# A change to a kernel

A Trainium2 kernel in raw Bass. Each change is traced through the code before it is run; then its result is given, and at the end why.

## The inputs

From the reference program:

~~~python
kernel_name = 'mk_recurrent_d1_jaxref_r8_94d95e'
~~~

The reference program's inputs, by name, type and shape:

~~~text
L0_attn_x: float32 [4, 512, 256]
L0_attn_Wq: float32 [256, 2048]
L0_attn_Wk: float32 [256, 512]
L0_attn_Wv: float32 [256, 512]
L0_attn_Wo: float32 [2048, 256]
L0_ffn_gate_w: float32 [16, 256]
L0_ffn_w_gate_up: float32 [16, 256, 352]
L0_ffn_w_down: float32 [16, 176, 256]
L0_ffn_shared_gate_up: float32 [256, 704]
L0_ffn_shared_down: float32 [352, 256]
~~~

## The kernel

This version passes the check below. Parts that the changes do not touch are left out, as marked.

~~~python
from contextlib import ExitStack
import concourse.bass as bass
from concourse import mybir
F32 = mybir.dt.float32
F16 = mybir.dt.float16
BF16 = mybir.dt.bfloat16
U32 = mybir.dt.uint32
ACT = mybir.ActivationFunctionType
ALU = mybir.AluOpType
AX = mybir.AxisListType
P = 128
B, S, D = 4, 512, 256
KC = D // P
TOK = B * S
NT = TOK // P
QT = S // P
NH, NKV, DH = 16, 4, 128
GH = NH // NKV
NG = B * NKV
E_ROUTED, INTER, TOP_K = 16, 176, 2
E_SHARED = 2
HC = INTER // 2
GU = 2 * INTER
WG, WD = KC * GU, 2 * D
WE = WG + WD
SHARED_ROWS = [min(P, E_SHARED * INTER - c * P) for c in range(-(-E_SHARED * INTER // P))]
SHARED_WG = E_SHARED * WG
SHARED_W = SHARED_WG + len(SHARED_ROWS) * D
assert SHARED_W <= E_SHARED * WE and len(SHARED_ROWS) <= 4 and SHARED_ROWS[:-1] == [P] * (len(SHARED_ROWS) - 1)
R_TILES = (TOP_K * TOK + E_ROUTED * (P - 1)) // P
E_GROUPS = -(-R_TILES // 4)
DX = D + 2
SH_STEPS = E_SHARED * NT
SH_FIRST = 20
SH_TILES = SH_FIRST // E_SHARED
ROUTED_END = SH_FIRST + R_TILES
STEPS = SH_STEPS + R_TILES
FILLS = 4
FILL_TILES = -(-R_TILES // FILLS)
SKIP = R_TILES % E_SHARED
# ... lines 41 to 49 stand in the diff
SCORE_UNITS = [[(3, 0)], [(2, 0), (0, 384)], [(1, 0)]]
PT_UNITS = [[(0, 0)], [(1, 0), (3, 384)], [(2, 0)]]
PT_AT = {0: 0, 1: 512, 3: 896, 2: 1024}
PT_UNIT_COLS = [(0, 512), (512, 512), (1024, 256)]
P_AT = [0, 128, 384, 768]
PCOLS = 1280
ITEMS_PROLOGUE = ["q0", "k", "q1", "q2", "q3"]
ITEMS_FIRST = ["q0", "v", "x10", "q1", "x11", "x20", "k", "x21", "x30", "q2", "q3", "x31"]
ITEMS_LOGITS = ["q0", "v", "g0", "q1", "o0", "g1", "k", "o1", "g2", "q2", "o2", "q3", "o3", "g3"]
ITEMS_RANK = ["q0", "v", "rank", "q1", "o0", "k", "o1", "q2", "o2", "q3", "o3"]
ITEMS_TILE = ["q0", "v", "q1", "o0", "k", "o1", "q2", "o2", "q3", "o3", "tile"]
ITEMS_LOOP = ["q0", "v", "q1", "o0", "k", "o1", "q2", "o2", "q3", "o3"]
ITEMS_LAST = ["v", "o0", "o1", "o2", "o3"]
ITEMS_EPILOGUE = ["o0", "o1", "o2", "o3"]
X_AT = [["x10"], ["x11", "x20"], ["x21", "x30"], ["x31"]]
SCATTER_FROM, LOOP_FROM, LATE = 6, 7, NG - 2
assert 2 * (LATE - SCATTER_FROM) == NT
ROT = ["q0", "q1", "k", "q2", "q3"]
ROT_BUF = {"q0": 0, "q1": 1, "q2": 0, "k": 2, "q3": 1}
ROT_BUF_PROLOGUE = {**ROT_BUF, "q2": 2}
EARLY_ITEMS = [ITEMS_FIRST, ITEMS_LOGITS, ITEMS_LOOP, ITEMS_LOOP, ITEMS_RANK, ITEMS_LOOP, ITEMS_TILE]
WEIGHTS_AT = {(0, 1): 4, (0, 3): 5, (1, 1): 6, (1, 3): 7, (2, 1): 8, (3, 3): 9}
WEIGHTS_HI_AT = {(0, 0): 4, (0, 2): 5, (1, 0): 6, (1, 2): 7, (2, 0): 8, (3, 1): 9}
WEIGHTS_BY = [4, 6, 8, 9, 10, 10, 10]
class Round:
    def __init__(self, i, kind="loop"):
        self.i, self.kind = i, kind
        self.first, self.last, self.prologue = kind == "first", kind == "last", kind == "prologue"
        self.early = i if isinstance(i, int) and 0 <= i < LOOP_FROM else None
        self.late = kind == "late"
# ... lines 80 to 107 left out
class Step:
    def __init__(self, n, like):
        self.n, self.like = n, like
        self.gu = like < STEPS
        self.t = self.projects(1)
        self.y = self.projects(LAG)
        self.after = like - ROUTED_END - FIRST_PAIR if like >= ROUTED_END else -GROUPS
    def projects(self, back):
        m = self.like - back
        return 0 <= m < STEPS and (self.routed(back) or self.place(back) % E_SHARED == E_SHARED - 1)
    def layers(self, back):
        if self.routed(back):
            return self.n - (back + SH_FIRST - SH_TILES - 1)
        m = self.like - back
        return (m + 1) // E_SHARED if m < SH_FIRST else SH_TILES + R_TILES + (m + 1 - ROUTED_END) // E_SHARED
    def parity(self, back):
        m = self.like - back
        return (m - SH_FIRST + SH_TILES + 1 if self.routed(back) else self.layers(back)) % 2
    def routed(self, back=0):
        return SH_FIRST <= self.like - back < ROUTED_END
    def tile(self, back=0):
        if self.routed(back):
            return self.n - (back + SH_FIRST)
        return (self.n - back if self.like - back < SH_FIRST else self.n - (back + R_TILES)) // E_SHARED
    def place(self, back=0):
        m = self.like - back
        return m + SKIP if m >= ROUTED_END else m
    def pair(self, back):
        return self.place(back) % 4 - (E_SHARED - 1)
    def ring(self, of, back=0):
        return (self.like - back) % of
def ffn_steps(step):
    for n in range(STEPS):
        step(Step(n, n))
    for n in range(STEPS, STEPS + LAG):
        step(Step(n, n))
def build(nc, x, wq, wk, wv, wo, gate_t, w_gate_up, w_down, shared_gu, shared_down, rope, ident, mask, iota, tri, rows, digits, out):
    with ExitStack() as ctx:
# ... lines 146 to 149 left out
        ident_f = sb("ident_f", [P, P], F32)
# ... lines 151 to 159 left out
        row_id = sb("row_id", [P, TOP_K * NT + FILL_TILES], F32)
# ... lines 161 to 176 left out
        sel_both = sb("sel", [P, TOP_K, NT, E_ROUTED], F32)
        sel = [sel_both[:, n] for n in range(TOP_K)]
        sel_b = sb("sel_b", [P, NT * E_ROUTED], BF16)
        prob = sb("prob", [P, NT, E_ROUTED], F32)
        pick_both = sb("pick", [P, TOP_K, NT, E_ROUTED], F32)
        pick = [pick_both[:, n] for n in range(TOP_K)]
        zsum = sb("zsum", [P, NT], F32)
        weight = sb("weight", [P, TOP_K, NT], F32)
# ... lines 185 to 191 left out
        rows_out = compare[:, 0:TOP_K * DX].rearrange("p (n d) -> p n d", d=DX)
        rows_hi = rows_out[:, :, 0:D // 2].bitcast(F16)
        rows_lo = rows_out[:, :, D // 2:D].bitcast(BF16)
        slot_now = sb("slot_now", [P, TOP_K], U32)
        slot_to = sb("slot_to", [P, NT, TOP_K], F32)
        tags = sb("tags", [P, NT, TOP_K, 2], F32)
# ... lines 198 to 201 left out
        before = sb("before", [P, E_ROUTED], F32)
# ... lines 203 to 233 left out
        taken[0] = 0
        expert_at = carve(E_ROUTED * WE, F32)
        expert_s = [expert_at.bitcast(F16), expert_at.bitcast(BF16)]
        xT_from = taken[0]
        xT = [split(KC * P) for _ in range(4)]
        xT_all = [arena[:, xT_from + r * KC * P:xT_from + (r + 1) * KC * P].bitcast(BF16) for r in range(4)]
        ys = carve(4 * D, F32).rearrange("p (r d) -> p r d", r=4)
        sg = carve(2 * INTER, F32).rearrange("p (r n) -> p r n", r=2)
        hid = carve(4 * INTER, F32)
        hT = [w.rearrange("p (r n) -> p r n", r=4) for w in split(4 * 2 * P)]
        hT_flat = [w.rearrange("p r n -> p (r n)") for w in hT]
        AHEAD = early_free // WE
        ROT_FROM = rot_from // WE
        GATED = STEPS + LAG - ROUTED_END - FIRST_PAIR - 1
        assert GATED >= EARLY_GROUPS
        HI_STEPS = [5 * n // 3 for n in range(E_ROUTED - AHEAD)]
        assert HI_STEPS[-1] < SH_FIRST
        nmax = sb("nmax", [P, 2, QT], F32)
        waited = sb("waited", [P, 2, len(SCORE_UNITS)], F32)
        rsum = sb("rsum", [P, 2, QT], F32)
        rinv = sb("rinv", [P, 2, QT], F32)
        x_back = stage[:, 0:NT * D].rearrange("p (t d) -> p t d", d=D)
        back = expert_at[:, 0:NT * TOP_K * D].rearrange("p (t k d) -> p t k d", t=NT, k=TOP_K)
        xs_dram = nc.dram_tensor("xs_dram", (R_TILES * P, DX), F32).ap()
        ys_dram = nc.dram_tensor("ys_dram", ((TOP_K * NT + R_TILES) * P, D), F32).ap()
        bank = [ctx.enter_context(nc.psum_tensor(f"bank{n}", [P, 512], F32)) for n in range(8)]
        score_bank, pt_bank, o_bank, misc_bank = bank[0:3], bank[3:5], bank[5], bank[6:8]
        gu_bank, hT_bank, y_bank = bank[0:2], bank[2:4], bank[4:6]
# ... lines 262 to 267 stand in the diff
        w_hi, w_lo = sem("w_hi"), sem("w_lo")
        var_ready, rooted = sem("var_ready"), sem("rooted")
        gate_lo, scaled, xn_first, xn_ready, xnT_ps, xnT_hi, xnT_lo = sem("gate_lo"), sem("scaled"), sem("xn_first"), sem("xn_ready"), sem("xnT_ps"), sem("xnT_hi"), sem("xnT_lo")
        rt, topped, rt_shift, rt_exp, rt_sum = sem("rt"), sem("topped"), sem("rt_shift"), sem("rt_exp"), sem("rt_sum")
        indexed, picked, differ, selected, chosen, weighed, tagged = (
            sem("indexed"), sem("picked"), sem("differ"), sem("selected"), sem("chosen"), sem("weighed"), sem("tagged"))
        scanned, ranked, held_ready, over_ready, tiles_known, offset_ready, slotted, to_sum = (
            sem("scanned"), sem("ranked"), sem("held_ready"), sem("over_ready"), sem("tiles_known"), sem("offset_ready"), sem("slotted"), sem("to_sum"))
        copied, placed, rows_written = sem("copied"), sem("placed"), sem("rows_written")
        slots_ready, tile_known = sem("slots_ready"), sem("tile_known")
        rows_ready, rows_split, scattered, rows_known = sem("rows_ready"), sem("rows_split"), sem("scattered"), sem("rows_known")
        meta_in = sem("meta_in")
        scores, maxed, exped, inverted, normed = sem("scores"), sem("maxed"), sem("exped"), sem("inverted"), sem("normed")
        pt_ps, pt_hi, pt_lo = sem("pt_ps"), sem("pt_hi"), sem("pt_lo")
        pv, o_hi, o_lo = sem("pv"), sem("o_hi"), sem("o_lo")
        misc_ps, misc_free = sem("misc_ps"), sem("misc_free")
        rot_add, rot_hi, rot_lo, v_hi = sem("rot_add"), sem("rot_hi"), sem("rot_lo"), sem("v_hi")
        shared_in, shared_hi, shared_w = sem("shared_in"), sem("shared_hi"), sem("shared_w")
        expert_in = [sem(f"expert_in{n}") for n in range(ERING)]
        expert_hi, expert_low = sem("expert_hi"), sem("expert_low")
        xs_in = [sem(f"xs_in{n}") for n in range(4)]
        ys_out = [sem(f"ys_out{n}") for n in range(4)]
        ys_ready = sem("ys_ready")
        gu_ps, silued, hidden, hT_ps, hT_hi, hT_lo, down_ps, y_done = (
            sem("gu_ps"), sem("silued"), sem("hidden"), sem("hT_ps"), sem("hT_hi"), sem("hT_lo"), sem("down_ps"), sem("y_done"))
        back_in = [sem(f"back_in{n}") for n in range(GROUPS)]
        x_again, late_sum, late_out = sem("x_again"), sem("late_sum"), sem("late_out")
        pair_sum, ffn_sum, gate_act, gated, summed, stored = sem("pair_sum"), sem("ffn_sum"), sem("gate_act"), sem("gated"), sem("summed"), sem("stored")
        PASSES = ((0, 0), (0, 1), (1, 0))
        W_CHUNKS = ["k", "q0", "v", "q1", "q2", "o0", "q3", "o1", "o2", "o3"]
        N_CHUNKS = len(W_CHUNKS)
        W_FIRST = 4
        def w_split(n):
            name = W_CHUNKS[n]
            dst = {"k": wkv_s, "v": wkv_s, "q": wq_s, "o": wo_s}[name[0]]
            at = {"k": 0, "v": 1}[name] if len(name) == 1 else int(name[1])
            return [t[:, at * SCOLS:(at + 1) * SCOLS] for t in dst]
        def w_stage(n):
            return stage[:, n % NSTG * SCOLS:(n % NSTG + 1) * SCOLS]
        X_TILES = (slice(0, QT), slice(QT, 2 * QT), slice(2 * QT, NT))
        LN_TILES = (slice(0, QT), slice(QT, NT))
        SCATTERED = 16 * TOP_K * NT
        fill = s_sb[:, 0:FILL_TILES * DX].rearrange("p (t d) -> p t d", d=DX)
        def o_cols(rd, j):
            return bass.ds(((rd.i + (j < 0)) % 2) * (GH * S) + j % GH * S, S)
        SHARED_AT = (ERING - E_SHARED) * WE
        def shared_parts(half):
            middle, full = SHARED_W // 2, SHARED_W - D
            parts = ((P, 0, middle),) if half == 0 else ((P, middle, full), (SHARED_ROWS[-1], full, SHARED_W))
            return [(slice(0, rows_), slice(a, b), slice(SHARED_AT + a, SHARED_AT + b)) for rows_, a, b in parts]
        def expert_parts(e):
            st, at = e % ERING * WE, 2 * e * WE
            for rows_, a, b in ((slice(0, P), 0, WG), (slice(0, HC), WG, WE)):
                yield stage[rows_, st + a:st + b], expert_s[0][rows_, at + a:at + b], expert_s[1][rows_, at + WE + a:at + WE + b]
        TE = [P, NT, E_ROUTED]
        EM = [P, E_ROUTED, E_ROUTED]
# ... lines 324 to 333 stand in the diff
                return [(slice(0, HC), slice(at, at + 2 * P), slice(0, 2 * P))]
            at, full = st.pair(1) * 2 * P, (len(SHARED_ROWS) - 1) * P
            return [(slice(0, P), slice(at, at + full), slice(0, full)),
                    (slice(0, SHARED_ROWS[-1]), slice(at + full, at + full + P), slice(full, full + P))]
        block = ctx.enter_context(nc.Block())
        @block.sync
        def _(sp):
            x_t, x_at = x.rearrange("b (t p) d -> p (b t) d", p=P), x_sb.rearrange("p (t d) -> p t d", d=D)
            def load_weights(n):
                name = W_CHUNKS[n]
                if name[0] == "o":
                    host = wo[int(name[1]) * GH * DH:(int(name[1]) + 1) * GH * DH, :].rearrange("(h p) n -> p h n", p=P)
                else:
                    host = {"k": wk, "v": wv, "q": wq}[name[0]].rearrange("(c p) n -> p c n", p=P)
                    if name[0] == "q":
                        host = host[:, :, int(name[1]) * GH * DH:(int(name[1]) + 1) * GH * DH]
                if n >= NSTG:
                    sp.wait_ge(w_lo, n - NSTG + 1)
                sp.dma_start(w_stage(n).rearrange("p (c n) -> p c n", n=host.shape[2]), host).then_inc(stage_in[n % NSTG], 16)
            def load_x(g):
                sp.dma_start(x_at[:, X_TILES[g]], x_t[:, X_TILES[g]]).then_inc(x_in[g], 16)
            load_x(0)
            sp.dma_start(ident_f[:], ident).then_inc(ident_in, 16)
            load_weights(0)
            load_weights(1)
            load_x(1)
            load_x(2)
            sp.dma_start(tab[:], rope.rearrange("a p s -> p a s")).then_inc(tab_in, 16)
            for n in range(2, W_FIRST):
                load_weights(n)
            for dst, host in ((mask_f, mask), (tri_f, tri), (iota_f[:], iota), (row_id[:], rows), (digit[:], digits)):
                sp.dma_start(dst, host).then_inc(const_in, 16)
            for n in range(W_FIRST, N_CHUNKS):
                load_weights(n)
            sp.wait_ge(filled, 1)
            xs_tiles = xs_dram.rearrange("(t p) d -> p t d", p=P)
            for c in range(FILLS):
                n = min(FILL_TILES, R_TILES - c * FILL_TILES)
                sp.dma_start(xs_tiles[:, c * FILL_TILES:c * FILL_TILES + n], fill[:, 0:n]).then_inc(fill_out, 16)
            sp.wait_ge(w_lo, N_CHUNKS)
            for half in range(E_SHARED):
                for c in range(KC):
                    at = SHARED_AT + half * WG + c * GU
                    sp.dma_start(stage[:, at:at + GU].rearrange("p (w n) -> p w n", w=2),
# ... lines 378 to 380 left out
            sp.dma_start(stage[:, at:at + full * D].rearrange("p (c n) -> p c n", c=full),
                         shared_down[0:full * P, :].rearrange("(c p) n -> p c n", p=P)).then_inc(shared_in, 16)
            sp.dma_start(stage[0:SHARED_ROWS[-1], at + full * D:at + (full + 1) * D], shared_down[full * P:, :]).then_inc(shared_in, 16)
            for e in range(E_ROUTED):
                if e == ERING - E_SHARED:
                    sp.wait_ge(shared_w, 2)
                if e >= ERING:
                    sp.wait_ge(expert_low, e - ERING + 1)
                at = e % ERING * WE
                sp.dma_start(stage[:, at:at + WG].rearrange("p (c n) -> p c n", c=KC),
                             w_gate_up[e].rearrange("(c p) n -> p c n", p=P)).then_inc(expert_in[e % ERING], 16)
                sp.dma_start(stage[0:HC, at + WG:at + WE].rearrange("p (c n) -> p c n", c=2),
                             w_down[e].rearrange("(c p) n -> p c n", p=HC)).then_inc(expert_in[e % ERING], 16)
                if e == ERING - 1:
                    sp.wait_ge(scattered, SCATTERED)
                    sp.dma_start(meta[:], xs_tiles[:, :, D:DX]).then_inc(meta_in, 16)
            def load_rows(m, k):
                host = xs_dram[bass.ds(m * P, P), 0:D].bitcast(BF16)
                sp.dma_start_transpose(xT_all[k].rearrange("p (c t) -> p c t", t=P), host).then_inc(xs_in[k], 16)
            sp.wait_ge(misc_free, ATTENTION_ITEMS)
            for m in range(4):
                load_rows(m, m)
            for m in range(4, R_TILES):
                sp.wait_ge(gu_ps, SH_FIRST + m - 3)
                load_rows(m, m % 4)
            sp.wait_ge(expert_low, E_ROUTED)
            sp.dma_start(x_back, x_t).then_inc(x_again, 16)
            sp.wait_ge(down_ps, SH_TILES + R_TILES)
            for n in range(4):
                sp.wait_ge(ys_out[n], 16 * ((R_TILES + 3 - n) // 4))
            ys_t = ys_dram[0:TOP_K * TOK, :].rearrange("(t p k) d -> p t k d", p=P, k=TOP_K)
            for g in range(GROUPS):
# ... lines 413 to 426 stand in the diff
            pool.memset(ones_b[:], 1.0).then_inc(zeroed, 1)
            pool.memset(mask_b[:, 0:S - P], 0.0).then_inc(mask_zero, 1)
            def weights_lo(n):
                hi, lo = w_split(n)
                pool.wait_ge(w_hi, n + 1)
                pool.tensor_tensor(lo, w_stage(n), hi, ALU.subtract).then_inc(w_lo, 1)
            for n in range(W_FIRST - 1):
                weights_lo(n)
            def rotate_sum(name, item):
                buf = ROT_BUF[name]
                pool.wait_ge(misc_free, item)
                pool.tensor_tensor(rot_a[buf], rot_a[buf], rot_b[buf], ALU.add).then_inc(rot_add, 1)
            def rotate_lo(name, count, bufs=ROT_BUF):
                buf = bufs[name]
                dst = kT[1] if name == "k" else qT[1][:, int(name[1]) * S:(int(name[1]) + 1) * S]
                hi = kT[0] if name == "k" else qT[0][:, int(name[1]) * S:(int(name[1]) + 1) * S]
                pool.wait_ge(rot_hi, count)
                pool.tensor_tensor(dst, rot_a[buf], hi, ALU.subtract).then_inc(rot_lo, 1)
            def divide(h, par):
                pool.wait_ge(inverted, h + 1)
                for qt in range(QT):
                    pr = probs[par][:, P_AT[qt]:P_AT[qt] + (qt + 1) * P]
                    ins = pool.tensor_tensor(pr, pr, rinv[:, par, qt:qt + 1].to_broadcast([P, (qt + 1) * P]), ALU.mult)
                ins.then_inc(normed, 1)
            rotate_lo("q0", PROLOGUE.rot("q0"))
            rotate_lo("k", PROLOGUE.rot("k"))
            rotate_sum("q1", PROLOGUE.item("q1"))
            rotate_lo("q1", PROLOGUE.rot("q1"))
# ... lines 455 to 458 left out
            pool.tensor_copy(fill[:, :, D + 1], row_id[:, TOP_K * NT:TOP_K * NT + FILL_TILES]).then_inc(filled, 1)
# ... lines 460 to 469 left out
            def rows_low(t):
                token = xn[:, bass.ds(t * D, D)].rearrange("p (o d) -> p o d", o=1).to_broadcast([P, TOP_K, D])
                pool.tensor_tensor(rows_lo, token, rows_hi, ALU.subtract).then_inc(rows_split, 1)
            def scatter(halves=range(TOP_K)):
# ... lines 474 to 479 left out
            def choose():
# ... lines 481 to 483 left out
                for n in range(TOP_K):
# ... lines 485 to 489 left out
            def weigh():
                pool.wait_ge(rt_exp, 1)
                for n in range(TOP_K):
                    ins = pool.tensor_tensor(pick[n], sel[n], prob[:], ALU.mult)
# ... lines 494 to 499 left out
            def tag():
                pool.wait_ge(rt_sum, 2)
                for n in range(TOP_K):
                    pool.tensor_tensor(tags[:, :, n, 0], weight[:, n, :], zsum[:], ALU.mult)
# ... lines 504 to 506 left out
                pool.tensor_scalar(steps128[:], iota_f[:, 0:E_ROUTED], float(P), None, ALU.mult)
# ... lines 508 to 513 left out
            def slots():
# ... lines 515 to 517 left out
                pool.tensor_scalar(offset[:], offset[:], float(P), None, ALU.mult).then_inc(offset_ready, 1)
# ... lines 519 to 523 left out
                for n in range(TOP_K):
                    ins = pool.tensor_tensor(pick[n], sel[n], slot[:], ALU.mult)
                ins.then_inc(to_sum, 1)
            def ahead_of_division(rd, j):
                if j == 1 and rd.late:
                    shared_lo(0)
                if j == 3 and rd.late:
# ... lines 531 to 586 left out
            round_(Round(LATE, "late"))
# ... lines 588 to 595 left out
            def add_pair(g):
                t = ffn_rows(g)
                pool.wait_ge(back_in[g], 16)
                pool.tensor_tensor(back[:, t, 0, :], back[:, t, 0, :], back[:, t, 1, :], ALU.add).then_inc(pair_sum, 1)
            def add_x(g):
                s = s_sb[:, ffn_cols(g)].rearrange("p (t d) -> p t d", d=D)
                if g == 0:
                    pool.wait_ge(x_again, 16)
                pool.wait_ge(gated, g + 1)
                pool.tensor_tensor(s, s, x_back[:, ffn_rows(g), :], ALU.add).then_inc(summed, 1)
            for g in range(EARLY_GROUPS):
                add_pair(g)
            for g in range(EARLY_GROUPS):
                add_x(g)
        @block.scalar
        def _(act):
# ... lines 612 to 639 left out
            act.copy(ident_b[:], ident_f[:]).then_inc(const_cast, 1)
# ... lines 641 to 663 left out
            def set_out(t):
                act.wait_ge(tagged, 1)
                act.wait_ge(slots_ready, 1)
                if not isinstance(t, int) or t > 0:
                    act.wait_ge(scattered, t * (16 * TOP_K))
                act.copy(rows_hi, xn[:, bass.ds(t * D, D)].rearrange("p (o d) -> p o d", o=1).to_broadcast([P, TOP_K, D]))
# ... lines 670 to 702 left out
            def round_(rd):
                for j in range(GH - 1):
# ... lines 705 to 710 left out
                    if j == 0:
# ... lines 712 to 725 left out
                        if rd.late:
# ... lines 727 to 741 left out
                    if rd.late and j == 1:
# ... lines 743 to 766 left out
            round_(Round(LATE, "late"))
# ... lines 768 to 771 left out
            def step(st):
                n = st.n
                if st.gu:
                    act.wait_ge(gu_ps, n + 1)
                    act.activation(sg[:, st.ring(2), :], gu_bank[st.ring(2)][:, 0:INTER], ACT.Silu).then_inc(silued, 1)
                if st.t:
                    act.wait_ge(hT_ps, st.layers(1))
                    for rows_, to, at in hidden_parts(st):
                        ins = act.copy(hT_flat[0][rows_, to], hT_bank[st.parity(1)][rows_, at])
                    ins.then_inc(hT_hi, 1)
                if st.y and st.routed(LAG):
                    m = st.tile(LAG)
                    act.wait_ge(down_ps, st.layers(LAG))
                    if st.like - LAG - SH_FIRST >= 4:
                        act.wait_ge(ys_out[st.ring(4, LAG)], stored_rows(st))
                    act.activation(ys[:, st.ring(4, LAG), :], y_bank[st.parity(LAG)][:, 0:D], ACT.Copy,
                                   scale=meta[:, bass.ds(m, 1), 0]).then_inc(ys_ready, 1)
                if st.like == SH_FIRST - 2:
                    act.wait_ge(meta_in, 16)
                    act.copy(row_u[:], meta[:, :, 1]).then_inc(rows_known, 1)
                if st.like in HI_STEPS:
                    expert_hi_part(HI_STEPS.index(st.like) + AHEAD)
                if 0 <= st.after - 1 < EARLY_GROUPS:
                    gate(st.after - 1)
            def gate(g):
                if g < EARLY_GROUPS:
                    act.wait_ge(ffn_sum, g + 1)
                    if g > 0:
                        act.wait_ge(gated, g)
# ... lines 801 to 813 stand in the diff
            chain = [0]
            def then(ins):
                chain[0] += 1
                ins.then_inc(rt, 1)
                dve.wait_ge(rt, chain[0])
            dve.wait_ge(const_cast, 1)
            dve.tensor_tensor(gate_s[1][:], gate_f[:].rearrange("p c e -> p (c e)"), gate_s[0][:], ALU.subtract).then_inc(gate_lo, 1)
            def statistics(g):
                dve.wait_ge(x_in[g], 16)
                for t in range(NT)[X_TILES[g]]:
                    ins = dve.bn_stats(stats[:, t, :], x_sb[:, t * D:(t + 1) * D])
                then(ins)
            def variances(g):
                for t in range(NT)[LN_TILES[g]]:
                    ins = dve.bn_aggr(mv[:, t, :], stats[:, t, :])
                then(ins)
                dve.tensor_scalar(var[:, LN_TILES[g]], mv[:, LN_TILES[g], 1], EPS, None, ALU.add).then_inc(var_ready, 1)
            def invert_roots(g):
                t = LN_TILES[g]
                v, r, inv = var[:, t], root[:, t], rstd[:, t]
                dve.wait_ge(rooted, g + 1)
                then(dve.reciprocal(inv, r))
                then(dve.tensor_tensor(r, inv, inv, ALU.mult))
                then(dve.tensor_tensor(r, r, v, ALU.mult))
                then(dve.tensor_scalar(r, r, -0.5, 1.5, ALU.mult, ALU.add))
                then(dve.tensor_tensor(inv, inv, r, ALU.mult))
            def normalise_first():
                for t in range(QT):
                    dve.tensor_scalar(xn_t[:, t, :], x_sb[:, t * D:(t + 1) * D], mv[:, t, 0:1], rstd[:, t:t + 1],
                                      ALU.subtract, ALU.mult).then_inc(xn_first, 1)
            def shifts():
                t = LN_TILES[1]
                then(dve.tensor_tensor(shift[:, t], mv[:, t, 0], rstd[:, t], ALU.mult))
                dve.tensor_scalar(shift[:, t], shift[:, t], -1.0, None, ALU.mult).then_inc(scaled, 1)
# ... lines 848 to 880 left out
            def sum_weights():
                dve.wait_ge(weighed, 1)
                for n in range(TOP_K):
# ... lines 884 to 896 left out
            def place(part):
                if part == 0:
                    dve.wait_ge(over_ready, 1)
                    dve.tensor_scalar(over, over, 0.0, None, ALU.is_gt).then_inc(placed, 1)
                if part == 1:
                    dve.wait_ge(placed, 1)
                    dve.tensor_reduce(tiles[:], over, AX.X, ALU.add).then_inc(placed, 1)
                if part == 2:
                    dve.wait_ge(placed, 2)
                    dve.tensor_tensor_scan(tiles_to[:], tiles[:], tiles[:], 0.0, ALU.add, ALU.max).then_inc(tiles_known, 1)
                if part == 3:
                    dve.wait_ge(to_sum, 1)
                    for n in range(TOP_K):
                        ins = dve.tensor_reduce(slot_to[:, :, n], pick[n], AX.X, ALU.add)
                    ins.then_inc(slots_ready, 1)
            def tile_experts(part):
                if part == 0:
# ... lines 914 to 916 left out
                if part == 1:
                    dve.wait_ge(placed, 3)
                    dve.tensor_reduce(tile_e[:], before[:], AX.X, ALU.add).then_inc(placed, 1)
                if part == 2:
# ... lines 921 to 925 left out
            def rotate_products(name, item, bank_n, freed, inverted_head=None, bufs=ROT_BUF):
# ... lines 927 to 931 left out
                dve.tensor_tensor(rot_a[buf], ps[:], tab[:, cos, :], ALU.mult)
# ... lines 933 to 935 left out
                dve.tensor_tensor(rot_b[buf][0:half, :], ps[half:DH, :], tab[half:DH, sin, :], ALU.mult)
                dve.tensor_tensor(rot_b[buf][half:DH, :], ps[0:half, :], tab[0:half, sin, :], ALU.mult).then_inc(misc_free, 1)
# ... lines 938 to 1072 left out
                rope("q3", None if rd.last else (rd.head(GH), 0))
                probs_lo(rd.head(3), 3, (2,))
                if rd.first:
                    x_items_lo(rd, X_AT[3])
                else:
                    add_projection(rd, 3)
                if rd.early == 1:
                    logits(rd, 3)
                if rd.early == 6:
                    tile_groups(rd)
            round_(Round(0, "first"))
            for n in range(1, LOOP_FROM):
                round_(Round(n, "pair" if n == SCATTER_FROM else "loop"))
            with dve.Fori(LOOP_FROM, LATE) as i:
                round_(Round(i, "pair"))
            round_(Round(LATE, "late"))
            round_(Round(NG - 1, "last"))
            output_lo(EPILOGUE, -1)
            for q in range(QT):
                add_projection(EPILOGUE, q)
            def add_shared(g):
                t = ffn_rows(g)
                y = y_sb[:, ffn_cols(g)].rearrange("p (t d) -> p t d", d=D)
                dve.wait_ge(y_done, (g + 1) * BACK)
                dve.wait_ge(pair_sum, g + 1)
                dve.tensor_tensor(y, y, back[:, t, 0, :], ALU.add).then_inc(ffn_sum, 1)
            def multiply(g):
                s = s_sb[:, ffn_cols(g)]
# ... lines 1101 to 1107 stand in the diff
                dve.wait_ge(gated, g + 1)
                dve.tensor_tensor(s, s, x_back[:, ffn_rows(g), :], ALU.add).then_inc(late_out, 1)
            def end_parts(n):
                if 0 <= n < EARLY_GROUPS:
                    add_shared(n)
                if 0 <= n - 2 < EARLY_GROUPS:
                    multiply(n - 2)
            def step(st):
                n = st.n
                if st.gu:
                    dve.wait_ge(silued, n + 1)
                    dve.tensor_tensor(hid[:, st.place() % 4 * INTER:(st.place() % 4 + 1) * INTER], gu_bank[st.ring(2)][:, INTER:GU], sg[:, st.ring(2), :], ALU.mult).then_inc(hidden, 1)
                if st.t:
                    dve.wait_ge(hT_hi, st.layers(1))
                    for rows_, to, at in hidden_parts(st):
                        ins = dve.tensor_tensor(hT_flat[1][rows_, to], hT_bank[st.parity(1)][rows_, at], hT_flat[0][rows_, to], ALU.subtract)
                    ins.then_inc(hT_lo, 1)
                if st.y and st.like - LAG < SH_FIRST:
                    d = st.tile(LAG)
                    dve.wait_ge(rows_split, d + 1)
                    dve.wait_ge(down_ps, st.layers(LAG))
                    dve.tensor_copy(y_sb[:, d * D:(d + 1) * D], y_bank[st.parity(LAG)][:, 0:D]).then_inc(y_done, 1)
# ... lines 1130 to 1139 stand in the diff
                for q in range(QT):
                    ins = pe.transpose(ps[:, q * P:(q + 1) * P], xn_t[:, b * QT + q, c * P:(c + 1) * P], ident_f[:])
                return ins
            def transpose_x_items(rd, items):
                for name in items:
                    b, c = int(name[1]), int(name[2])
                    pe.wait_ge(xn_ready, b)
                    pe.wait_ge(misc_free, rd.item(name) - 2)
                    transpose_xn(b, c, misc_bank[rd.bank(name)]).then_inc(misc_ps, 1)
            pe.wait_ge(ident_in, 16)
            for q in range(QT):
                pe.wait_ge(xn_first, q + 1)
                for c in range(KC):
                    ins = pe.transpose(xnT_bank[c][:, q * P:(q + 1) * P], xn_t[:, q, c * P:(c + 1) * P], ident_f[:])
                    if q == QT - 1:
                        ins.then_inc(xnT_ps, 1)
            def router(rd, b):
                pe.wait_ge(gate_lo, 1)
                pe.wait_ge(misc_free, rd.item(f"g{b}") - 2)
                ps = misc_bank[rd.bank(f"g{b}")]
                for q in range(QT):
                    at = b * S + q * P
                    for c in range(KC):
                        for n, (a, m) in enumerate(PASSES):
                            ins = pe.matmul(ps[:, q * E_ROUTED:(q + 1) * E_ROUTED], xnT[a][:, c * TOK + at:c * TOK + at + P],
                                            gate_s[m][:, c * E_ROUTED:(c + 1) * E_ROUTED],
                                            start=(c == 0 and n == 0), stop=(c == KC - 1 and n == 2))
                ins.then_inc(misc_ps, 1)
# ... lines 1168 to 1180 left out
            def project(rd, name):
# ... lines 1182 to 1190 left out
                for c in range(KC):
                    for n, (a, m) in enumerate(PASSES):
# ... lines 1193 to 1195 left out
            def project_values(rd):
# ... lines 1197 to 1202 left out
                for q in range(QT):
                    for c in range(KC):
                        for n, (a, m) in enumerate(PASSES):
# ... lines 1206 to 1209 left out
            def score(h, j, queries, keys, reuse):
# ... lines 1211 to 1213 left out
                for u, unit in enumerate(SCORE_UNITS):
                    if reuse:
                        pe.wait_ge(exped, h * 3 + u - 2)
                    for qt, col in unit:
                        n_k = (qt + 1) * P
                        for n, (a, m) in enumerate(PASSES):
# ... lines 1220 to 1222 left out
            def transpose_probs(h, j, units, first):
                for u in units:
# ... lines 1225 to 1228 left out
                    for kt, col in PT_UNITS[u]:
                        for qt in range(kt, QT):
                            ins = pe.transpose(pt_bank[(3 * j + u) % 2][:, col + (qt - kt) * P:col + (qt - kt + 1) * P],
                                               probs[j % 2][:, P_AT[qt] + kt * P:P_AT[qt] + (kt + 1) * P], ident_f[:])
                    ins.then_inc(pt_ps, 1)
            def weigh_values(rd, j):
# ... lines 1235 to 1239 left out
                for kt in (0, 1, 3, 2):
# ... lines 1241 to 1243 left out
                    for n, (a, m) in enumerate(PASSES):
# ... lines 1245 to 1247 left out
            def project_out(rd, q):
# ... lines 1249 to 1253 left out
                for j in range(GH):
                    if rd is EPILOGUE and j == GH - 1:
                        pe.wait_ge(o_lo, rd.i * GH)
                    for n, (a, m) in enumerate(PASSES):
# ... lines 1258 to 1322 left out
            round_(Round(LATE, "late"))
# ... lines 1324 to 1328 left out
            def load_experts(st):
                experts[0] = pe.value_load(group_u[0:1, bass.ds(st.tile() // GROUP, 1)], min_val=0, max_val=E_ROUTED ** (GROUP + LAG) - 1)
            def weights(st, back=0):
                if st.routed(back):
                    k = st.ring(GROUP, back)
                    before = st.routed(st.ring(GROUP)) and k > st.ring(GROUP)
                    e = experts[0] // E_ROUTED ** (k + LAG - (GROUP if before else 0)) % E_ROUTED
                    return [w[:, bass.ds(e * (2 * WE) + n * WE, WE)] for n, w in enumerate(expert_s)]
                return shared_s
            def step(st):
                n = st.n
                if st.like == SH_FIRST:
# ... lines 1341 to 1343 left out
                if st.gu:
                    gu = gu_bank[st.ring(2)][:, 0:GU]
                    if st.like == 0:
                        pe.wait_ge(shared_w, 2)
                    if st.like >= 2:
                        pe.wait_ge(hidden, n - 1)
                    if st.routed():
                        if st.like == SH_FIRST:
                            pe.wait_ge(expert_low, E_ROUTED)
                        pe.wait_ge(xs_in[st.ring(4)], (st.tile() - st.ring(4)) * 4 + 16)
                        tokens, chunk = xT[st.ring(4)], P
                    else:
                        tokens, chunk = [w[:, st.tile() * P:TOK + (st.tile() + 1) * P] for w in xnT], TOK
                    w, half = weights(st), 0 if st.routed() else st.place() % E_SHARED
                    for c in range(KC):
                        for p, (a, b) in enumerate(PASSES):
                            ins = pe.matmul(gu, tokens[a][:, c * chunk:c * chunk + P], w[b][:, half * WG + c * GU:half * WG + (c + 1) * GU],
                                            start=(c == 0 and p == 0), stop=(c == KC - 1 and p == 2))
                    ins.then_inc(gu_ps, 1)
                if st.t:
                    pe.wait_ge(hidden, n)
                    if st.like > 2 * E_SHARED:
                        pe.wait_ge(hT_lo, st.layers(1) - 2)
                    at = (st.ring(4, 1) if st.routed(1) else st.pair(1)) * INTER
                    for c, rows_ in enumerate((HC, HC) if st.routed(1) else SHARED_ROWS):
                        ins = pe.transpose(hT_bank[st.parity(1)][0:rows_, c * P:(c + 1) * P], hid[:, at:at + rows_], ident_f[:])
                        at += rows_
                    ins.then_inc(hT_ps, 1)
                if st.y:
                    w = weights(st, LAG)
                    if st.routed(LAG) and not st.routed(LAG + 2):
                        pe.wait_ge(y_done, SH_TILES - 1 + st.like - LAG - SH_FIRST)
                    elif st.routed(LAG):
                        pe.wait_ge(ys_ready, st.tile(LAG) - 1)
                    elif st.like - LAG >= ROUTED_END:
                        if st.tile(LAG) < SH_TILES + 2 * BACK:
                            pe.wait_ge(ys_ready, R_TILES - 1 + (st.tile(LAG) - SH_TILES) // BACK)
                    elif st.tile(LAG) >= 2:
                        pe.wait_ge(y_done, st.tile(LAG) - 1)
                    late = st.like - LAG >= ROUTED_END
                    joins = late and st.tile(LAG) % BACK > 0
                    y = late_cols(st.tile(LAG)) if late else y_bank[st.parity(LAG)][:, 0:D]
                    at = (st.ring(4, LAG) if st.routed(LAG) else st.pair(LAG)) * 2 * P
                    chunks, down = ((HC, HC), WG) if st.routed(LAG) else (SHARED_ROWS, SHARED_WG)
                    pe.wait_ge(hT_hi, st.layers(LAG))
                    for p, (a, b) in enumerate(PASSES):
                        if p == 2:
                            pe.wait_ge(hT_lo, st.layers(LAG))
                        for c, rows_ in enumerate(chunks):
                            ins = pe.matmul(y, hT_flat[a][0:rows_, at + c * P:at + (c + 1) * P],
                                            w[b][0:rows_, down + c * D:down + (c + 1) * D],
                                            start=(c == 0 and p == 0 and not joins), stop=(c == len(chunks) - 1 and p == 2 and not late))
# ... lines 1396 to 1409 stand in the diff
    import numpy as np
    import concourse.bacc as bacc
    from concourse.bass_utils import run_bass_kernel_spmd
    pos = np.arange(S, dtype=np.float32)
    half = DH // 2
    inv_freq = (1.0 / 10000.0 ** (np.arange(half, dtype=np.float32) / np.float32(half))).astype(np.float32)
    freqs = np.outer(pos, inv_freq).astype(np.float32)
    cos = np.cos(np.concatenate([freqs, freqs], -1)).astype(np.float64)
    sin = np.sin(np.concatenate([freqs, freqs], -1)).astype(np.float64)
    scale = (pos.astype(np.float64) + 32.0) / 64.0
    xs = np.stack([np.repeat(scale[:, None], half, 1), np.repeat(1.0 / scale[:, None], half, 1)], -1).reshape(S, DH)
    sgn = np.concatenate([-np.ones(half), np.ones(half)])
    qs, ks = xs / np.sqrt(DH), 1.0 / xs
    tables = [cos * qs, np.roll(sin * sgn * qs, -half, 1), cos * ks, np.roll(sin * sgn * ks, -half, 1)]
    rope = np.ascontiguousarray(np.stack([t.T for t in tables]).astype(np.float32))
    token = np.arange(NT)[None, None] * P + np.arange(P)[:, None, None]
    rows = (TOP_K * token + np.arange(TOP_K)[None, :, None]).reshape(P, TOP_K * NT)
    empty = TOP_K * TOK + np.arange(FILL_TILES)[None] * P + np.arange(P)[:, None]
    rows = np.concatenate([rows, empty], 1).astype(np.float32)
    tile, group = np.arange(P)[:, None], np.arange(E_GROUPS)[None]
    place = tile - GROUP * group + LAG
    digits = np.where((place >= 0) & (place < GROUP + LAG) & (tile < R_TILES), float(E_ROUTED) ** np.clip(place, 0, GROUP + LAG - 1), 0.0)
    arrays = {
        "x": inputs["L0_attn_x"], "wq": inputs["L0_attn_Wq"], "wk": inputs["L0_attn_Wk"], "wv": inputs["L0_attn_Wv"],
        "wo": inputs["L0_attn_Wo"], "gate_t": np.asarray(inputs["L0_ffn_gate_w"]).T, "w_gate_up": inputs["L0_ffn_w_gate_up"],
        "w_down": inputs["L0_ffn_w_down"], "shared_gu": inputs["L0_ffn_shared_gate_up"], "shared_down": inputs["L0_ffn_shared_down"],
        "rope": rope, "ident": np.eye(P, dtype=np.float32),
        "mask": np.where(np.tril(np.ones((P, P), bool)), 0.0, -1e30).astype(np.float32),
# ... lines 1438 to 1442 left out
    aps = [nc.dram_tensor(n, a.shape, mybir.dt.from_np(a.dtype), kind="ExternalInput").ap() for n, a in arrays.items()]
    aps.append(nc.dram_tensor("out", (B, S, D), F32, kind="ExternalOutput").ap())
    build(nc, *aps)
    return run_bass_kernel_spmd(nc, [arrays], core_ids=[0]).results[0]["out"]
~~~

## The check

Each version is built for the chip and then run in the instruction-level simulator with its race detector on. The run must end, and the outputs must be finite and agree with the reference within bounds. A version can fail by a data race, a semaphore race, a deadlock, NaN or inf, wrong values, a read of memory that it has not written, or a refusal by the build. The simulator fills memory that was never written with NaN and refuses most reads of bytes that still belong to an earlier tile.

## Change 1, to the kernel above

~~~diff
--- before.py
+++ after.py
@@ -41,9 +41,11 @@
 GROUP = 4
 BACK = 2
 GROUPS = NT // BACK
-FIRST_PAIR = 6
+FIRST_PAIR = 7
 EARLY_GROUPS = SH_TILES // BACK
 assert SH_TILES % BACK == 0
+PARTS = [slice(g * BACK, (g + 1) * BACK) for g in range(GROUPS - 1)] + [slice(t, t + 1) for t in range(NT - BACK, NT)]
+EARLY_PARTS = EARLY_GROUPS
 LAG = 2
 assert E_ROUTED ** (GROUP + LAG) <= 2 ** 24
 EPS = 1e-5
@@ -262,6 +264,9 @@
         xnT_bank = bank[6:8]
         late_bank = [y_bank[(SH_TILES + R_TILES + 1) % 2], y_bank[(SH_TILES + R_TILES) % 2], bank[6]]
         gate_bank = [bank[7]] * EARLY_GROUPS + late_bank
+        def gate_cols(part):
+            t = PARTS[part]
+            return gate_bank[t.start // BACK][:, t.start % BACK * D:(t.start % BACK + t.stop - t.start) * D]
         x_in, ident_in, const_in, tab_in, gate_in = [sem("x_in0"), sem("x_in1"), sem("x_in2")], sem("ident_in"), sem("const_in"), sem("tab_in"), sem("gate_in")
         stage_in = [sem(f"stage_in{n}") for n in range(NSTG)]
         const_cast, zeroed, filled, fill_out, mask_zero = sem("const_cast"), sem("zeroed"), sem("filled"), sem("fill_out"), sem("mask_zero")
@@ -324,10 +329,10 @@
         over = compare[:, 0:E_ROUTED * E_ROUTED].rearrange("p (e m) -> p e m", m=E_ROUTED)
         def over_t(ap):
             return ap.rearrange("p (o e) -> p o e", o=1).to_broadcast(TE)
-        def ffn_cols(g):
-            return slice(g * BACK * D, (g + 1) * BACK * D)
-        def ffn_rows(g):
-            return slice(g * BACK, (g + 1) * BACK)
+        def ffn_cols(part):
+            return slice(PARTS[part].start * D, PARTS[part].stop * D)
+        def ffn_rows(part):
+            return PARTS[part]
         def hidden_parts(st):
             if st.routed(1):
                 at = st.ring(4, 1) * 2 * P
@@ -413,14 +418,13 @@
                 t = slice(g * BACK, (g + 1) * BACK)
                 sp.dma_start(back[:, t], ys_t[:, t]).then_inc(back_in[g], 16)
             out_t = out.rearrange("b (t p) d -> p (b t) d", p=P)
-            for g in range(GROUPS):
+            for g, t in enumerate(PARTS):
                 if g < EARLY_GROUPS:
                     sp.wait_ge(summed, g + 1)
                 else:
                     sp.wait_ge(late_out, g - EARLY_GROUPS + 1)
-                t = slice(g * BACK, (g + 1) * BACK)
                 sp.dma_start(out_t[:, t], s_sb[:, t.start * D:t.stop * D].rearrange("p (t d) -> p t d", d=D)).then_inc(stored, 16)
-            sp.wait_ge(stored, 16 * GROUPS)
+            sp.wait_ge(stored, 16 * len(PARTS))
         @block.gpsimd
         def _(pool):
             pool.memset(s_sb[:], 0.0).then_inc(zeroed, 1)
@@ -801,13 +805,13 @@
                     y = y_sb[:, ffn_cols(g)]
                 else:
                     act.wait_ge(late_sum, g - EARLY_GROUPS + 1)
-                    y = gate_bank[g][:]
-                act.activation(gate_bank[g][:], y, ACT.Silu).then_inc(gate_act, 1)
+                    y = gate_cols(g)
+                act.activation(gate_cols(g), y, ACT.Silu).then_inc(gate_act, 1)
             def stored_rows(st):
                 m = st.tile(LAG)
                 return (m - st.ring(4, LAG)) * 4
             ffn_steps(step)
-            for g in range(EARLY_GROUPS, GROUPS):
+            for g in range(EARLY_GROUPS, len(PARTS)):
                 gate(g)
         @block.vector
         def _(dve):
@@ -1101,7 +1105,7 @@
                 if g == 0:
                     dve.wait_ge(misc_free, ATTENTION_ITEMS)
                 dve.wait_ge(gate_act, g + 1)
-                dve.tensor_tensor(s, gate_bank[g][:], s, ALU.mult).then_inc(gated, 1)
+                dve.tensor_tensor(s, gate_cols(g), s, ALU.mult).then_inc(gated, 1)
             def add_x(g):
                 s = s_sb[:, ffn_cols(g)].rearrange("p (t d) -> p t d", d=D)
                 dve.wait_ge(x_again, 16)
@@ -1130,10 +1134,12 @@
                 end_parts(st.after)
             ffn_steps(step)
             multiply(EARLY_GROUPS)
-            for g in range(EARLY_GROUPS + 1, GROUPS):
+            multiply(EARLY_GROUPS + 1)
+            add_x(EARLY_GROUPS)
+            add_x(EARLY_GROUPS + 1)
+            for g in range(EARLY_GROUPS + 2, len(PARTS)):
                 multiply(g)
-                add_x(g - 1)
-            add_x(GROUPS - 1)
+                add_x(g)
         @block.tensor
         def _(pe):
             def transpose_xn(b, c, ps):
@@ -1396,14 +1402,16 @@
                     ins.then_inc(down_ps, 1)
                 if STEPS - 1 <= st.like:
                     add_routed(EARLY_GROUPS + st.like - STEPS + 1)
+                if st.like == STEPS + LAG - 1:
+                    add_routed(len(PARTS) - 1)
             def late_cols(t):
                 g = t // BACK
                 return gate_bank[g][:, t % BACK * D:(t % BACK + 1) * D]
             def add_routed(g):
-                pe.wait_ge(back_in[g], 16)
+                pe.wait_ge(back_in[PARTS[g].start // BACK], 16)
                 for k in range(TOP_K):
-                    ins = pe.matmul(gate_bank[g][:].rearrange("p (t d) -> p t d", d=D), ident_f[:], back[:, ffn_rows(g), k, :],
-                                    start=False, stop=(k == TOP_K - 1))
+                    ins = pe.matmul(gate_cols(g).rearrange("p (t d) -> p t d", d=D), ident_f[:], back[:, ffn_rows(g), k, :],
+                                    start=False, stop=(k == TOP_K - 1 and PARTS[g].stop % BACK == 0))
                 ins.then_inc(late_sum, 1)
             ffn_steps(step)
 def kernel(**inputs):
~~~

### Trace

1. The diff, hunk by hunk.
 - Constants: `FIRST_PAIR` 6 to 7; new `PARTS`, `EARLY_PARTS`.
 - `gate_cols(part)`: a column range inside `gate_bank`, banks 4, 5, 6, 7.
 - `ffn_cols`, `ffn_rows`: indexed through `PARTS`.
 - Sync tail: output stores per part; waits on `summed`, `late_out`, `stored`.
 - Scalar `gate`: Silu in place on `gate_cols(g)`; late loop to `len(PARTS)`.
 - Vector `multiply`: reads `gate_cols(g)`; tail order of `multiply` and `add_x` changed.
 - Tensor: an extra `add_routed(len(PARTS) - 1)`; `back_in` index, output columns and `stop` changed.

2. Constants. R_TILES = 6128 // 128 = 47, SH_TILES = 10, ROUTED_END = 67, STEPS = 79, GROUPS = 8, EARLY_GROUPS = 5. `PARTS` has seven two-tile slices, 0:2 to 12:14, then 14:15 and 15:16, nine in all. GATED = 79 + 2 - 67 - 7 - 1 = 6, so `assert GATED >= EARLY_GROUPS` holds.

3. Does the later `FIRST_PAIR` drop an early group? `st.after` is `like - 74`, and `like` ends at 80, so it ends at 6. `add_shared(n)` runs at after 0 to 4, scalar `gate(after - 1)` at after 1 to 5, `multiply(n - 2)` at after 2 to 6. All five groups run before the tail.

4. Could that shift deadlock? `gate(g)` and `multiply(g-1)` both fall at after = g+1. Scalar waits `gated >= g` at the end of its step, after the `silued` and `hT_hi` increments that Vector needs to reach `end_parts` in the same step. `multiply(g)` comes one step later and waits `gate_act >= g+1`. No cycle appears.

5. Bank map. `late_bank[0]` is `y_bank[58 % 2]`, bank 4; `late_bank[1]` is `y_bank[57 % 2]`, bank 5; the third is bank 6. So part 5 fills bank 4, part 6 bank 5, part 7 has bank 6 columns 0:256 (14 // 2 = 7, 14 % 2 = 0), part 8 has bank 6 columns 256:512. Shapes agree: part 7's matmul output is [128, 1, 256], and its moving operand `back[:, 14:15, k, :]` is the same. Bounds are good.

6. Stores and counts. Sync waits `late_out` 1, 2, 3, 4 for parts 5 to 8. Vector issues `add_x(5)`, `add_x(6)`, then `multiply(7)`, `add_x(7)`, `multiply(8)`, `add_x(8)`, so the increments arrive in part order. `add_x(g)` waits `gated >= g+1`, which its own earlier multiply supplies. Nine stores give 144 = `16 * len(PARTS)`. `back_in[PARTS[g].start // BACK]` reads index 7 for both last parts, within the eight semaphores. These close.

7. Accumulation on bank 6. Tile 14 is projected at like = 78 ((78 - 49) // 2 = 14) with `start` true; its bits are cleared over the bank. Tile 15 comes at like = 80 with `joins` true, so it overwrites clear columns 256:512. After that, in the same step, `add_routed(7)` (5 + 80 - 79 + 1 = 7) accumulates on columns 0:256 and `add_routed(8)` on 256:512, all `start=False`. Parts 5 and 6 go at like 78 and 79, after tiles 11 and 13 are finished at like 72 and 76. The sums are arithmetically right. Part 7 stops at 15, odd, so its second matmul has `stop` False; part 8 sets it. The Trainium skill says `last_mm` has no observable effect on hardware.

8. Now bank sharing in time. Part 7's last matmul carries `ins.then_inc(late_sum, 1)`, bringing `late_sum` to 3. Scalar's `gate(7)` waits `late_sum >= 7 - 5 + 1 = 3`, then reads and writes `gate_cols(7)` in bank 6. Is Tensor away from bank 6 by then? Its next instructions are those of `add_routed(8)`: `back_in[7]` has already been waited on at full count, so the wait passes at once, and two matmuls write bank 6 columns 256:512 on all partitions. Nothing waits for `gate_act` in between.

9. Do disjoint columns make that safe? The Trainium skill's PSUM page states that two different engines on one bank and 32-partition quadrant at the same time raise a collision even when they touch disjoint columns, and that a semaphore guard must go by bank and quadrant. Both accesses cover all 128 partitions of bank 6, so the pair is an unordered bank conflict. If Scalar has finished `gate(6)`, its start at `late_sum` 3 falls directly onto Tensor's part-8 matmuls.

10. A second pair. `gate(8)` waits only `late_sum >= 4`; the `gated` wait in `gate` sits under `if g < EARLY_GROUPS`. Vector's `multiply(7)` waits `gate_act >= 8` and reads bank 6 columns 0:256. Scalar's `gate(8)` may be accessing bank 6 columns 256:512 then, since `gate(7)` releases Vector and `gate(8)` follows it on the same queue. Early groups, all in bank 7, are ordered by `act.wait_ge(gated, g)`; parts 7 and 8 have no counterpart. In the version before, each late group had a whole bank, so the question did not exist.

11. Could an indirect chain order the pair of step 8? Tensor's last waits before part 8 are `hT_hi`, `hT_lo` and `back_in[7]`; none is incremented by `gate(7)`, which itself needs part 7's completion on Tensor. No chain runs from `gate(7)` to part 8's matmuls, and `gate(7)` does not wait for `late_sum` 4. The suspicion stands.

12. Weighing. Counts, shapes, accumulation and the early shift hold. Splitting the last group put two parts in bank 6 with Tensor, Scalar and Vector on it unordered. The first to be met is Tensor's `add_routed(8)` against Scalar's `gate(7)`; the Scalar and Vector pair comes next. If the detector looked only at bytes the columns would be disjoint and the version would pass; a bank conflict is the more likely forecast.

Verdict before the run: it fails with a data race (chance of passing: 22 in 100).

### Result

The version failed with a data race.

~~~text
PsumBankConflict: PSUM bank conflict (core 0): Activation READ(bank6) and the earlier PE WRITE(bank6) both use PSUM bank 6, partitions 0-31, and nothing orders them: the earlier instruction is PE instruction #4989 and engine Activation is only synchronized with PE instructions through #4987.
Prior Instruction I-12422 :  PE Matmult out=[dt.float32@bank6_set+256:[[512, 128], [1, 256]]] in=[dt.float32@arena_set+7936:[[25600, 128], [1, 256]], dt.float32@ident_f_set:[[128, 128], [1, 128]]] start_tensor_calc=False stop_tensor_calc=True tile_size=(128, 128) tile_position=(0, 0)  update:S[late_sum]++1
Current Instruction I-2571 : ACT Activation wait:S[late_sum]>=3 out=[dt.float32@bank6_set:[[512, 128], [1, 256]]] in=[dt.float32@bank6_set:[[512, 128], [1, 256]], 0, 1, 0] func=ActivationFunctionType.Silu  update:S[gate_act]++1
~~~

## Trying a fix

Step 8 found it: Activation I-2571 is `gate(7)`, released at `late_sum>=3`, part 7's second matmul, PE #4987. PE #4989, I-12422, is part 8's last matmul on `bank6_set+256`. Step 10's Scalar and Vector pair needs the same separation.

~~~diff
--- before.py
+++ after.py
@@ -263,9 +263,9 @@
         gu_bank, hT_bank, y_bank = bank[0:2], bank[2:4], bank[4:6]
         xnT_bank = bank[6:8]
-        late_bank = [y_bank[(SH_TILES + R_TILES + 1) % 2], y_bank[(SH_TILES + R_TILES) % 2], bank[6]]
+        late_bank = [y_bank[(SH_TILES + R_TILES + 1) % 2], y_bank[(SH_TILES + R_TILES) % 2], bank[6], bank[7]]
         gate_bank = [bank[7]] * EARLY_GROUPS + late_bank
         def gate_cols(part):
             t = PARTS[part]
-            return gate_bank[t.start // BACK][:, t.start % BACK * D:(t.start % BACK + t.stop - t.start) * D]
+            return gate_bank[part][:, 0:(t.stop - t.start) * D]
         x_in, ident_in, const_in, tab_in, gate_in = [sem("x_in0"), sem("x_in1"), sem("x_in2")], sem("ident_in"), sem("const_in"), sem("tab_in"), sem("gate_in")
         stage_in = [sem(f"stage_in{n}") for n in range(NSTG)]
@@ -1385,8 +1385,10 @@
                         if st.tile(LAG) < SH_TILES + 2 * BACK:
                             pe.wait_ge(ys_ready, R_TILES - 1 + (st.tile(LAG) - SH_TILES) // BACK)
+                        if st.tile(LAG) == NT - 1:
+                            pe.wait_ge(gated, EARLY_GROUPS)
                     elif st.tile(LAG) >= 2:
                         pe.wait_ge(y_done, st.tile(LAG) - 1)
                     late = st.like - LAG >= ROUTED_END
-                    joins = late and st.tile(LAG) % BACK > 0
+                    joins = late and st.tile(LAG) not in [t.start for t in PARTS]
                     y = late_cols(st.tile(LAG)) if late else y_bank[st.parity(LAG)][:, 0:D]
                     at = (st.ring(4, LAG) if st.routed(LAG) else st.pair(LAG)) * 2 * P
@@ -1406,11 +1408,12 @@
                     add_routed(len(PARTS) - 1)
             def late_cols(t):
-                g = t // BACK
-                return gate_bank[g][:, t % BACK * D:(t % BACK + 1) * D]
+                part = max(n for n, tiles_ in enumerate(PARTS) if tiles_.start <= t)
+                at = t - PARTS[part].start
+                return gate_bank[part][:, at * D:(at + 1) * D]
             def add_routed(g):
                 pe.wait_ge(back_in[PARTS[g].start // BACK], 16)
                 for k in range(TOP_K):
                     ins = pe.matmul(gate_cols(g).rearrange("p (t d) -> p t d", d=D), ident_f[:], back[:, ffn_rows(g), k, :],
-                                    start=False, stop=(k == TOP_K - 1 and PARTS[g].stop % BACK == 0))
+                                    start=False, stop=(k == TOP_K - 1))
                 ins.then_inc(late_sum, 1)
             ffn_steps(step)
~~~

Part 8 moves to bank 7, so parts 7 and 8 share no bank on any engine. Tile 15 starts its own accumulation there after `gated` reaches 5, when the early groups have left bank 7. That count comes from `multiply(4)` at like 80, which needs nothing Tensor issues after like 79, so no deadlock is expected. The main risk is an unprinted use of bank 7 or a fault the first one hid. Chance of passing: 88 in 100.

The patched version passed the check.

The run confirms that the conflict on bank 6 is gone and that the `gated` wait neither deadlocks nor races in the simulator; the patched version was not run on a chip. The patch cures the fault and keeps the nine parts. It gives up one overlap: tile 15's projection, and `add_routed(7)` queued behind it, now wait for `multiply(4)`. No hunk was tested alone.

## Why change 1 failed

The deciding rule is the Trainium skill's PSUM page: accesses by two engines must be guarded by bank and quadrant, since disjoint columns of one bank collide too. In the starting kernel each late group had its own bank, and its single Silu followed its last matmul.

A run on a chip would go wrong if the accesses overlap (not run): the page gives `PSUM_COLLISION` and wrong data.

The trace in hindsight. The forecast before the first run was right, and steps 8 and 9 decided it. The recount agrees: 47 tiles, 79 steps, tile 14 at like 78, tile 15 at like 80, nine parts, 9 × 16 = 144. The result settles the doubt in step 12: for two engines on one PSUM bank the detector goes by bank and partitions, not by bytes. Step 10's second pair, `gate(8)` against `multiply(7)` in bank 6, was real by the printed waits, but the message does not name it. The patched version does not have it, because part 8 lies in bank 7.

To carry over. When a PSUM group is split so that two engines may access its parts at the same time, check that the parts lie in different banks or quadrants, or that a semaphore orders every pair of engines on the shared bank; disjoint columns are not enough.
